# A change to a kernel

A Trainium2 kernel in raw Bass. Each change is traced through the code before it is run; then its result is given, and at the end why.

## The inputs

From the reference program:

~~~python
kernel_name = 'mk_seq_preln_d1_jaxref_r4_d07f15'
_drawn_inputs = setup_inputs
def setup_inputs(seed: int=0):
    np.random.seed(seed)
    _w = jnp.asarray
    def _L0_attn_setup():
        import jax, jax.numpy as jnp
        import numpy as np
        D_MODEL = 256
        NUM_HEADS = 16
        D_HEAD = 64
        N_CTX = 512
        BATCH = 2
        SEQ = 512
        NEG = 10000000000.0
        key = jax.random.key(seed)
        kx, kk, kq, kv, ko = jax.random.split(key, 5)
        s = 1.0 / np.sqrt(D_MODEL)
        x = jax.random.normal(kx, (BATCH, SEQ, D_MODEL), dtype=jnp.float32)
        W_K = jax.random.normal(kk, (NUM_HEADS, D_HEAD, D_MODEL), dtype=jnp.float32) * s
        W_Q = jax.random.normal(kq, (NUM_HEADS, D_HEAD, D_MODEL), dtype=jnp.float32) * s
        W_V = jax.random.normal(kv, (NUM_HEADS, D_HEAD, D_MODEL), dtype=jnp.float32) * s
        W_O = jax.random.normal(ko, (D_MODEL, D_HEAD * NUM_HEADS), dtype=jnp.float32) * s
        return {'x': x, 'W_K': W_K, 'W_Q': W_Q, 'W_V': W_V, 'W_O': W_O}
    _L0_attn_in = _L0_attn_setup()
    def _L0_ffn_setup():
        import jax, jax.numpy as jnp
        import numpy as np
        NUM_EXPERTS = 8
        TOP_K = 2
        D_MODEL = 256
        EXPERT_CAP = 128
        B, S = (4, 512)
        key = jax.random.key(seed)
        ks = jax.random.split(key, 4)
        scale = 1.0 / np.sqrt(D_MODEL)
        x = jax.random.normal(ks[0], (B, S, D_MODEL), dtype=jnp.float32)
        gate_w = jax.random.normal(ks[1], (D_MODEL, NUM_EXPERTS), dtype=jnp.float32) * scale
        w1 = jax.random.normal(ks[2], (NUM_EXPERTS, D_MODEL, EXPERT_CAP), dtype=jnp.float32) * scale
        b1 = jnp.zeros((NUM_EXPERTS, EXPERT_CAP), dtype=jnp.float32)
        w2 = jax.random.normal(ks[3], (NUM_EXPERTS, EXPERT_CAP, D_MODEL), dtype=jnp.float32) * (1.0 / np.sqrt(EXPERT_CAP))
        b2 = jnp.zeros((NUM_EXPERTS, D_MODEL), dtype=jnp.float32)
        return {'x': x, 'gate_w': gate_w, 'w1': w1, 'b1': b1, 'w2': w2, 'b2': b2}
    _L0_ffn_in = _L0_ffn_setup()
    _d = {'L0_attn_x': _L0_attn_in['x'], 'L0_attn_W_K': _L0_attn_in['W_K'], 'L0_attn_W_Q': _L0_attn_in['W_Q'], 'L0_attn_W_V': _L0_attn_in['W_V'], 'L0_attn_W_O': _L0_attn_in['W_O'], 'L0_ffn_gate_w': _L0_ffn_in['gate_w'], 'L0_ffn_w1': _L0_ffn_in['w1'], 'L0_ffn_b1': _L0_ffn_in['b1'], 'L0_ffn_w2': _L0_ffn_in['w2'], 'L0_ffn_b2': _L0_ffn_in['b2']}
    _x0 = _d['L0_attn_x']
    _d['L0_attn_x'] = jax.random.normal(jax.random.fold_in(jax.random.key(seed), 1), (8, 512, 256), dtype=_x0.dtype)
    del _x0
    return _d
def setup_inputs(seed=0):
    import zlib
    import numpy as np
    out = dict(_drawn_inputs(seed))
    spreads = {'L0_ffn_b1': (0.0, 0.1), 'L0_ffn_b2': (0.0, 0.1)}
    factors = {}
    for name, (base, spread) in spreads.items():
        noise = np.random.default_rng([zlib.crc32(name.encode()), seed]).standard_normal(out[name].shape)
        drawn = base * np.exp(spread * noise) if base else spread * noise
        out[name] = jnp.asarray(drawn.astype(out[name].dtype))
    for name, factor in factors.items():
        out[name] = (out[name] * factor).astype(out[name].dtype)
    return out
~~~

## The kernel

This version passes the check below. Parts that the changes do not touch are left out, as marked.

~~~python
from contextlib import ExitStack
import concourse.bass as bass
from concourse import mybir
ALU = mybir.AluOpType
ACT = mybir.ActivationFunctionType
AX = mybir.AxisListType
F32 = mybir.dt.float32
F32R = mybir.dt.float32r
P = 128
BANK = 512
NEG = 10000000000.0
EPS = 1e-5
EULER = 2.718281828459045
FLT_MAX = 3.4028234e38
def span(start, size):
    return bass.ds(start, size)
def wait(eng, sem, b, per_batch, k):
    if isinstance(b, int):
        if b * per_batch + k > 0:
            eng.wait_ge(sem, b * per_batch + k)
    else:
        eng.wait_ge(sem, b * per_batch + k)
def wait_alone(eng, sem, b, per_batch, k, passed):
    wait(eng, sem, b, per_batch, k)
    if not isinstance(b, int):
        eng.sem_inc(passed, 1)
def build_layer(nc, x, wq_t, wk_t, wv_t, wo_t, gate_w, w1, b1_t, w2, b2, out):
    NB, SEQ, D = x.shape
    F = wq_t.shape[1]
    NE, _, CAP = w1.shape
    DH = 64
    NH = F // DH
    NPAIR = NH // 2
    NT = SEQ // P
    NC = D // P
    NG = F // P
    HALF = NPAIR // 2
    SCALE = DH ** -0.5
    SW = P * NT * (NT + 1) // 2
    WSZ = NC * F
    assert SEQ == BANK and CAP == P and NC * F == NG * D == NE * NC * CAP == NE * D
    assert NT == 4 and NPAIR == 8 and NC == 2 and NB % 2 == 0 and NE == 8
    S_AT = [P * t * (t + 1) // 2 for t in range(NT)]
    PT_AT = {0: 0, 1: 512, 3: 896, 2: 1024}
    PT_UNITS = [((0,), 512), ((1, 3), 512), ((2,), 256)]
    SC_UNITS = [((3,), (0,)), ((2,), (0,)), ((1, 0), (0, 256))]
    AUX = 14
    K_V1, K_O1, K_XNT, K_V0, K_O0 = (0, 3, 4, 5), (1, 2), (6, 7), (8, 11, 12, 13), (9, 10)
    def aux_k(b, k):
        if isinstance(b, int) and b == 0 and 0 <= k < 4:
            return 6 + (k == 3)
        return 4 + k - (1 if isinstance(b, int) and b == NB - 1 and k > 8 else 0)
    aux_o1_last = AUX * (NB - 1) + aux_k(NB - 1, K_O0[1]) + 1
    aux_moe = aux_o1_last + 2
    with ExitStack() as ctx:
        def sb(name, shape, dt=F32):
            return ctx.enter_context(nc.sbuf_tensor(name, shape, dt))
        def bank(name):
            return ctx.enter_context(nc.psum_tensor(name, [P, BANK], F32))
        def sem(name):
            return ctx.enter_context(nc.semaphore(name))
# ... lines 62 to 64 left out
        xn = sb("xn", [P, NT, D])
# ... lines 66 to 93 left out
        before = sb("before", [P, NE, NE])
# ... lines 95 to 100 left out
        def w_part(i, part):
            return w_split[:, (2 * i + part) * WSZ:(2 * i + part + 1) * WSZ]
# ... lines 103 to 120 left out
        aux_bank = bank("aux_bank")
        sc_bank = [bank(f"sc_bank{i}") for i in range(3)]
        pt_bank = [bank(f"pt_bank{i}") for i in range(2)]
        z_bank = bank("z_bank")
# ... lines 125 to 142 left out
        xn_ready = sem("xn_ready")
        aux_ready, aux_free = sem("aux_ready"), sem("aux_free")
# ... lines 145 to 150 left out
        sc_masked = sem("sc_masked")
# ... lines 152 to 155 left out
        pt_copied = sem("pt_copied")
        z_ready = sem("z_ready")
        z_hi, z_lo = sem("z_hi"), sem("z_lo")
# ... lines 159 to 173 left out
        gates_hi, gates_lo = sem("gates_hi"), sem("gates_lo")
        pick_ready = sem("pick_ready")
        moe_w_hi, moe_w_lo = sem("moe_w_hi"), sem("moe_w_lo")
        res_ready = sem("res_ready")
        zero_set = sem("zero_set")
# ... lines 179 to 181 left out
        XNT_SLOTS = [(3, 1), (4, 0)]
        V0_SLOTS = [(4, 1), (6, 0), (6, 1), (7, 0)]
        O0_SLOTS = [(5, 0), (5, 1)]
        STATS_SLOT, NORM_SLOT = (0, 0), (1, 0)
        MOE_STATS_SLOT = (4, 1)
        GATES_SLOT, W1_SLOT, W2_SLOT = (3, 1), (6, 0), (7, 0)
        LOGIT_SLOT, LOGIT_BACK_SLOT, SELECT_SLOT = (4, 1), (6, 0), (7, 1)
        def after(slot):
            p, ab = slot
            return (p, 1) if ab == 0 else (p + 1, 0)
        XNT_EXPERTS = [1, 2]
        LOGITS_AT, LOGIT_BACK_AT, SELT_AT = 3, 3, 7
        GATES_AT, SELECT_AT = 5, 6
        ROUTE = 12
        ROUTE_HEAD, ROUTE_GATES, ROUTE_COMPARE, ROUTE_SELECT = 2, 5, 6, 10
        def wait_z_used(eng, b, p):
            if p >= 0:
                wait(eng, aux_ready, b, AUX, aux_k(b, (K_O1 if p < HALF else K_O0)[1]) + 1)
            elif isinstance(b, int):
                wait(eng, aux_ready, b - 1, AUX, aux_k(b - 1, K_O0[1]) + 1)
            else:
                wait(eng, aux_ready, b, AUX, aux_k(b, K_O0[1]) + 1 - AUX)
        block = ctx.enter_context(nc.Block())
        def batches(eng, body):
            with eng.Fori(1, NB - 2, 2) as i:
                body(i, 1)
                body(i + 1, 0)
        def x_tiles(b, t, n):
            return x_sb[:, span(b * (NT * D) + t * D, n * D)]
        w_raw = [buf[:, :, 0:WSZ // 2] for buf in (pt_sb[:, 0], pt_sb[:, 1], s_sb, pt_sb[:, 1])]
        start_bank = [aux_bank, z_bank]
        @block.sync
        def _(sp):
            sp.dma_start(x_tiles(0, 0, NT).rearrange("p (t d) -> p t d", t=NT),
                         x[0].rearrange("(t p) d -> p t d", p=P)).then_inc(d_x0, 16)
            weights = [w.rearrange("(c p) f -> p c f", p=P) for w in (wk_t, wq_t, wv_t)]
            for i in range(3):
                sp.dma_start(w_raw[i], weights[i]).then_inc(d_w[i], 16)
            sp.dma_start(x_tiles(1, 0, NT).rearrange("p (t d) -> p t d", t=NT),
                         x[1].rearrange("(t p) d -> p t d", p=P)).then_inc(d_x1, 16)
            sp.wait_ge(w_lo, 2)
            for c in range(2):
                sp.dma_start(w_raw[3][:, c, :].rearrange("p (g d) -> p g d", g=NG // 2),
                             wo_t[c * (F // 2):(c + 1) * (F // 2), :].rearrange("(g p) d -> p g d", p=P))\
                  .then_inc(d_w[3], 16)
            sp.dma_start(b1_sb[:, :], b1_t).then_inc(d_small, 16)
            sp.wait_ge(const_set, 7)
            sp.dma_start(gate_raw[:, :, 0:NE], gate_w.rearrange("(c p) e -> p c e", p=P)).then_inc(d_small, 16)
            def duplicate(b, per, k, buf):
                wait_alone(sp, kq_lo, b, 2 * per, 2 * k + 1, passed)
                wait(sp, d_dup, b, 32 * per, 32 * k)
                for head, (src, dst) in enumerate(((0, 64), (64, 0))):
                    sp.dma_start(k_dup[dst:dst + 64, buf, head, :, :].bitcast(F32),
                                 k_dup[src:src + 64, buf, head, :, :].bitcast(F32)).then_inc(d_dup, 16)
            def batch(b, first_pair=1, last_pair=NPAIR):
                for p in range(first_pair, last_pair + 1):
                    duplicate(b, NPAIR, p, p % 2)
            duplicate(0, 0, 0, 0)
            batch(0, last_pair=1)
            for b in range(2, NB):
                sp.dma_start(x_tiles(b, 0, NT).rearrange("p (t d) -> p t d", t=NT),
                             x[b].rearrange("(t p) d -> p t d", p=P)).then_inc(d_x, 16)
            batch(0, first_pair=2)
            batches(sp, lambda b, q: batch(b))
            batch(NB - 1, last_pair=NPAIR - 2)
            sp.wait_ge(z_ready, NPAIR * (NB - 1) + HALF)
            for a in range(NT):
                sp.dma_start(w1_raw[:, a, :].rearrange("p (e c h) -> p e c h", e=2, c=NC),
                             w1[2 * a:2 * a + 2].rearrange("e (c p) h -> p e c h", p=P)).then_inc(d_w1, 16)
            sp.wait_ge(zero_set, 1)
            for t in range(NT):
                sp.dma_start(b2_raw[32 * t:32 * t + NE, :], b2).then_inc(d_b2, 16)
            batch(NB - 1, NPAIR - 1, NPAIR - 1)
            sp.wait_ge(moe_w_lo, 1)
            for a in range(NT):
                sp.dma_start(w1_raw[:, a, :].rearrange("p (e d) -> p e d", e=2),
                             w2[2 * a:2 * a + 2].rearrange("e p d -> p e d")).then_inc(d_w2, 16)
            with sp.Fori(0, NB) as m:
                sp.wait_ge(res_ready, 2 * m + 2)
                sp.dma_start(out[span(m, 1)].rearrange("b (t p) d -> p (b t) d", p=P),
                             x_tiles(m, 0, NT).rearrange("p (t d) -> p t d", t=NT)).then_inc(d_out, 16)
            sp.wait_ge(d_out, 16 * NB)
        @block.gpsimd
        def _(pool):
            pool.memset(minus_half[:, :], -0.5).then_inc(const_set, 1)
            pool.memset(euler[:, :], EULER).then_inc(const_set, 1)
            pool.memset(ident[:, :], 0.0).then_inc(const_set, 1)
            pool.memset(mask[:, :], 0.0).then_inc(const_set, 1)
            pool.memset(before[:, :, :], 1.0).then_inc(const_set, 1)
            pool.memset(sel_pad[:, :, :], 0.0).then_inc(const_set, 1)
            pool.memset(gate_raw[:, :, :], 0.0).then_inc(const_set, 1)
            pool.wait_ge(const_set, 7)
            pool.affine_select(out=ident[:, :], in_=ident[:, :], compare_op=ALU.not_equal, fill=1.0,
                               base=0, pattern=[[-1, P]], channel_multiplier=1).then_inc(const_set, 1)
            pool.affine_select(out=mask[:, SEQ - P:SEQ], in_=mask[:, SEQ - P:SEQ], compare_op=ALU.is_ge,
                               fill=-NEG, base=0, pattern=[[-1, P]], channel_multiplier=1).then_inc(const_set, 1)
            pool.affine_select(out=before[:, :, :], in_=before[:, :, :], compare_op=ALU.is_ge, fill=0.0,
                               base=-1, pattern=[[1, NE], [-1, NE]], channel_multiplier=0).then_inc(const_set, 1)
            def rsqrt(c, k):
                wait_alone(pool, ln_step, c, 2, 2 * k + 2, passed)
                pool.tensor_scalar(var_eps[:, :], bn_mv[:, :, 1], EPS, None, ALU.add).then_inc(pool_step, 1)
                wait(pool, pool_step, c, 1, k + 1)
                pool.tensor_tensor(rstd[:, :], var_eps[:, :], minus_half[:, :], ALU.pow).then_inc(rstd_ready, 1)
            def rsqrt_moe(c, k):
                b = c + k
                wait_alone(pool, ln_moe_step, c, 2, 2 * k + 2, passed)
                pool.tensor_scalar(var_moe[:, :], mv_moe[:, :, 1], EPS, None, ALU.add)\
                    .then_inc(moe_pool_step, 1)
                wait(pool, moe_pool_step, c, 2, 2 * k + 1)
                pool.tensor_tensor(rstd_moe[:, span(b * NT, NT)], var_moe[:, :], minus_half[:, :], ALU.pow)\
                    .then_inc(moe_pool_step, 1)
                wait(pool, moe_pool_step, c, 2, 2 * k + 2)
                wait(pool, mean_moe_ready, c, 1, k + 1)
                pool.tensor_tensor(shift_moe[:, span(b * NT, NT)], mean_moe[:, :], rstd_moe[:, span(b * NT, NT)],
                                   ALU.mult).then_inc(rstd_moe_ready, 1)
            def route_exp_part(m, k):
                wait(pool, route_step, m, ROUTE, ROUTE * k + ROUTE_HEAD)
                pool.tensor_tensor(gate[:, :, :].rearrange("p t e -> p (t e)"), euler[:, :],
                                   logit[:, :, :].rearrange("p t e -> p (t e)"), ALU.pow).then_inc(route_exp, 1)
            def batch(b, q):
                rsqrt(b, 1)
                rsqrt_moe(b, -1)
            rsqrt(0, 0)
            for i in (2, 3):
                pool.wait_ge(w_hi, i + 1)
                pool.tensor_tensor(w_part(i, 1).rearrange("p (c f) -> p c f", c=2), w_raw[i],
                                   w_part(i, 0).rearrange("p (c f) -> p c f", c=2).bitcast(F32), ALU.subtract)\
                    .then_inc(vo_lo, 1)
            rsqrt(0, 1)
            batches(pool, batch)
            pool.wait_ge(aux_ready, AUX * (NB - 1) + aux_k(NB - 1, K_XNT[1]) + 1)
            pool.memset(b2_raw, 0.0).then_inc(zero_set, 1)
            rsqrt_moe(NB - 1, -1)
            route_exp_part(0, 0)
            for count, src, hi, lo in ((2, w1_raw, w_part(1, 0).rearrange("p (a n) -> p a n", a=NT),
                                        w_part(1, 1).rearrange("p (a n) -> p a n", a=NT)),
                                       (3, b2_raw, b2s[0], b2s[1])):
                pool.wait_ge(moe_w_hi, count)
                pool.tensor_tensor(lo, src, hi.bitcast(F32), ALU.subtract).then_inc(moe_w_lo, 1)
            rsqrt_moe(NB, -1)
            route_exp_part(0, 1)
            batches(pool, lambda m, q: route_exp_part(m, 1))
        @block.scalar
        def _(act):
            def weight_hi(i, src, dst, landed, count, done):
                act.wait_ge(landed, count)
                act.activation(dst, src, ACT.Copy).then_inc(done, 1)
            def attention_weight_hi(i, count=16):
                weight_hi(i, w_raw[i], w_part(i, 0).rearrange("p (c f) -> p c f", c=2), d_w[i], count, w_hi)
            def xnt_hi(b, per, k, u, buf, bank=aux_bank):
                wait(act, aux_ready, b, per, k + 1)
                act.activation(xnT[:, buf, 0, u, :], bank[:, :], ACT.Copy).then_inc(xn_hi, 1)
            def v_unit(b, k, half, t):
                wait(act, aux_ready, b, AUX, aux_k(b, k) + 1)
                v_copy(half, t, aux_bank)
            def first_v_unit(t):
                act.wait_ge(aux_ready, NC + t + 1)
                v_copy(0, t, start_bank[t % 2])
            def v_copy(half, t, bank):
                act.activation(v_sb[:, t, half * SEQ:(half + 1) * SEQ], bank[:, :], ACT.Copy)\
                   .then_inc(aux_free, 1)
            def k_hi(b, p, buf):
                wait(act, kq_ready, b, 2 * NPAIR, 2 * p + 1)
                wait(act, d_dup, b, 32 * NPAIR, 32 * (p - 1))
                for head in range(2):
                    r = slice(64 * head, 64 * head + 64)
                    last = act.activation(k_dup[r, buf, head, 0, :], kq_bank[r, :], ACT.Copy)
                last.then_inc(kq_hi, 1)
            def q_hi(b, p, buf):
                wait(act, kq_ready, b, 2 * NPAIR, 2 * p + 2)
                for head in range(2):
                    r = slice(64 * head, 64 * head + 64)
                    last = act.activation(q_stk[r, buf, head, :], kq_bank[r, :], ACT.Copy)
                last.then_inc(kq_hi, 1)
            def exps(b, h, order):
                for t in order:
                    wait(act, sc_masked, b, 4 * NH, 4 * h + NT - t)
                    s = s_sb[:, h % 2, S_AT[t]:S_AT[t] + P * (t + 1)]
                    act.activation(s, s, ACT.Exp, bias=neg_max[:, h % 2, t:t + 1], scale=-1.0,
                                   accum_out=row_sum[:, h % 2, t:t + 1]).then_inc(exp_done, 1)
            def pt_copy(b, h, unit):
                n = 3 * h + unit
                wait(act, pt_ready, b, 3 * NH, n + 1)
                tiles, width = PT_UNITS[unit]
                at = PT_AT[tiles[0]]
                pair = h // 2
                if unit == 0:
                    wait(act, z_ready, b, NPAIR, pair - 1)
                act.activation(pt_sb[:, pair % 2, h % 2, at:at + width], pt_bank[n % 2][:, 0:width], ACT.Copy)\
                   .then_inc(pt_copied, 1)
            def z_part(b, p):
                wait(act, z_ready, b, NPAIR, p + 1)
                wait_z_used(act, b, p)
                act.activation(zT[:, 0, p % HALF, :], z_bank[:, :], ACT.Copy).then_inc(z_hi, 1)
            def normalise_moe(c, k, aux, ka, tiles=range(NT)):
                wait(act, norm_step, c, 1, k + 1)
                wait(act, aux_ready, *aux, ka)
                for t in tiles:
                    last = act.activation(xn[:, t, :], x_tiles(c + k, t, 1), ACT.Identity,
# ... lines 381 to 383 left out
            def batch(b, q, first=False, last=False):
                for p in range(NPAIR):
                    for ab in range(2):
                        h = 2 * p + ab
                        slot = (p, ab)
                        if ab == 0 and not (first and p < 2):
                            z_part(b, p - 2)
                        if not (last and p == NPAIR - 1):
                            (k_hi if ab == 0 else q_hi)(b, p + 1, (p + 1) % 2)
                        for half, slots, ks in ((1, V1_SLOTS, K_V1), (0, V0_SLOTS, K_V0)):
                            for t in range(NT):
                                skip = last and half == 0
                                if slot == after(slots[t]) and not skip:
                                    v_unit(b, ks[t], half, t)
                        for u in range(NC):
                            if slot == after(XNT_SLOTS[u]):
                                xnt_hi(b, AUX, aux_k(b, K_XNT[u]), u, 1 - q)
                        if last and slot == after(LOGIT_SLOT):
                            logitT_copy(0, 0, aux_bank)
                        has_prev = not (first and h == 0)
                        if ab == 1:
                            exps(b, h, (3,))
                        if first and h == 3:
                            act.wait_ge(vo_lo, 2)
                        if has_prev:
                            pt_copy(b, h - 1, 0)
                        if ab == 0:
                            exps(b, h, (3,))
                        exps(b, h, (2,))
                        if has_prev:
                            pt_copy(b, h - 1, 1)
                        exps(b, h, (1, 0))
                        if has_prev:
                            pt_copy(b, h - 1, 2)
                        if first and h == 0:
                            for t in (2, 3):
                                first_v_unit(t)
                            attention_weight_hi(3, 32)
                        if last and slot == NORM_SLOT:
                            normalise_moe(0, 0, (b, AUX), aux_k(0, K_XNT[1]) + 1 - AUX)
                        if last:
                            prepare_experts(slot)
            def prepare_experts(slot):
                if slot == GATES_SLOT:
                    weight_hi(2, gate_raw[:, :, :], gates_w[:, 0], d_small, 32, gates_hi)
                    for t in range(NT):
                        r = slice(32 * t, 32 * t + 32)
                        last = act.activation(pick[r, :], ident[r, 32 * t:32 * t + NE], ACT.Copy)
                    last.then_inc(pick_ready, 1)
                if slot == W1_SLOT:
                    weight_hi(0, w1_raw, w_part(0, 0).rearrange("p (a n) -> p a n", a=NT), d_w1, 16 * NT, moe_w_hi)
# ... lines 435 to 437 left out
                if slot == W2_SLOT:
                    weight_hi(1, w1_raw, w_part(1, 0).rearrange("p (a n) -> p a n", a=NT), d_w2, 16 * NT, moe_w_hi)
                    weight_hi(2, b2_raw, b2s[0], d_b2, 16 * NT, moe_w_hi)
            def logitT_copy(m, k, bank):
                wait(act, route_ready, m, 3, 3 * k + 1)
                act.activation(logitT, bank[0:32, :], ACT.Copy).then_inc(logitT_ready, 1)
            attention_weight_hi(0)
            for u in range(NC):
                xnt_hi(0, 0, u, u, 0, start_bank[u])
            attention_weight_hi(1)
            attention_weight_hi(2)
            k_hi(0, 0, 0)
            q_hi(0, 0, 0)
            for t in range(2):
                first_v_unit(t)
            batch(0, 0, first=True)
            batches(act, lambda b, q: batch(b, q))
            batch(NB - 1, 1, last=True)
            z_part(NB, -2)
            for unit in range(3):
                pt_copy(NB, -1, unit)
            z_part(NB, -1)
            def selT_copy(m, k, q):
                wait(act, route_ready, m, 3, 3 * k + 3)
                for t in range(NT):
                    act.activation(selT[q][32 * t:32 * t + 32, t * P:(t + 1) * P],
                                   route_bank[32 * t:32 * t + 32, 0:P], ACT.Copy).then_inc(selT_ready, 1)
            def experts(m, q, last=False):
                for e in range(NE):
                    wait(act, up_ready, m, NE, e + 1)
                    wait(act, h_sel_ready, m, NE, e - 1)
                    act.activation(h_sb[e % 2], up_bank[e % 2][:, :], ACT.Gelu, bias=b1_sb[:, e:e + 1])\
                       .then_inc(h_ready, 1)
                    if not last and e == 0:
                        normalise_moe(m, 1, (m, 2), aux_moe, (0, 1))
                    wait(act, h_sel_ready, m, NE, e + 1)
                    wait(act, y_ready, m, NE, e - 1)
                    act.activation(h_hi[e % 2], h_sel[e % 2], ACT.Copy).then_inc(h_hi_ready, 1)
                    if not last and e == 0:
                        normalise_moe(m, 1, (m, 2), aux_moe, (2, 3))
                    if not last and e in XNT_EXPERTS:
                        u = XNT_EXPERTS.index(e)
                        xnt_hi(m, 2, aux_moe + u, u, 1 - q)
                    if not last and e == LOGITS_AT:
                        logitT_copy(m, 1, route_bank)
                    if not last and e == SELT_AT:
                        selT_copy(m, 1, 1 - q)
            selT_copy(0, 0, 0)
            experts(0, 0)
            batches(act, lambda m, q: experts(m, q))
            experts(NB - 1, 1, last=True)
        @block.vector
        def _(dve):
            def weight_lo(src, hi, dst, ready, count, done):
                dve.wait_ge(ready, count)
                dve.tensor_tensor(dst, src, hi.bitcast(F32), ALU.subtract).then_inc(done, 1)
            def stats(c, k, b):
                for t in range(NT):
                    last = dve.bn_stats(bn_parts[:, t, :], x_tiles(b, t, 1))
                last.then_inc(ln_step, 1)
                wait_alone(dve, ln_step, c, 2, 2 * k + 1, passed)
                for t in range(NT):
                    last = dve.bn_aggr(bn_mv[:, t, :], bn_parts[:, t, :])
                last.then_inc(ln_step, 1)
            def stats_moe(c, k):
                b = c + k
                if isinstance(b, int):
                    dve.wait_ge(rstd_moe_ready, b)
                for t in range(NT):
                    last = dve.bn_stats(bn_parts[:, t, :], x_tiles(b, t, 1))
                last.then_inc(ln_moe_step, 1)
                wait_alone(dve, ln_moe_step, c, 2, 2 * k + 1, passed)
                for t in range(NT):
                    last = dve.bn_aggr(mv_moe[:, t, :], bn_parts[:, t, :])
                last.then_inc(ln_moe_step, 1)
                wait(dve, ln_moe_step, c, 2, 2 * k + 2)
                dve.tensor_scalar(mean_moe[:, :], mv_moe[:, :, 0], -1.0, None, ALU.mult)\
                   .then_inc(mean_moe_ready, 1)
# ... lines 516 to 522 left out
            def normalise(c, k, b, aux, ka):
                wait(dve, rstd_ready, c, 1, k + 1)
                wait(dve, aux_ready, *aux, ka)
                for t in range(NT):
                    last = dve.tensor_scalar(xn[:, t, :], x_tiles(b, t, 1), bn_mv[:, t, 0:1],
                                             rstd[:, t:t + 1], ALU.subtract, ALU.mult)
                last.then_inc(xn_ready, 1)
            def xnt_lo(c, k, u, buf, bank=aux_bank):
                wait(dve, xn_hi, c, 2, 2 * k + u + 1)
                dve.tensor_tensor(xnT[:, buf, 1, u, :], bank[:, :], xnT[:, buf, 0, u, :].bitcast(F32),
                                  ALU.subtract).then_inc(aux_free, 1)
            def k_lo(b, p, buf):
                wait(dve, kq_hi, b, 2 * NPAIR, 2 * p + 1)
                for head in range(2):
                    r = slice(64 * head, 64 * head + 64)
                    last = dve.tensor_tensor(k_dup[r, buf, head, 1, :], kq_bank[r, :],
                                             k_dup[r, buf, head, 0, :].bitcast(F32), ALU.subtract)
                last.then_inc(kq_lo, 1)
            def q_lo(b, p, buf):
                wait(dve, kq_hi, b, 2 * NPAIR, 2 * p + 2)
                for head in range(2):
                    r = slice(64 * head, 64 * head + 64)
# ... lines 545 to 548 left out
            def mask_and_max(b, h):
                wait(dve, pt_ready, b, 3 * NH, 3 * (h - 1))
                for unit, (tiles, cols) in enumerate(SC_UNITS):
                    wait_alone(dve, sc_ready, b, 3 * NH, 3 * h + unit + 1, passed)
                    for t, at in zip(tiles, cols):
                        n = P * (t + 1)
                        dve.tensor_tensor_reduce(
                            out=s_sb[:, h % 2, S_AT[t]:S_AT[t] + n], in0=sc_bank[unit][:, at:at + n],
                            in1=mask[:, SEQ - n:SEQ], scale=-SCALE, scalar=FLT_MAX, op0=ALU.add, op1=ALU.min,
                            accum_out=neg_max[:, h % 2, t:t + 1]).then_inc(sc_masked, 1)
            def divide(b, h):
                for i, (lo_t, hi_t) in enumerate(((2, 4), (0, 2))):
                    wait(dve, exp_done, b, 4 * NH, 4 * h + 2 * i + 2)
                    dve.reciprocal(row_inv[:, h % 2, lo_t:hi_t], row_sum[:, h % 2, lo_t:hi_t]).then_inc(inv_done, 1)
                    wait(dve, inv_done, b, 2 * NH, 2 * h + i + 1)
                    for t in (hi_t - 1, lo_t):
                        s = s_sb[:, h % 2, S_AT[t]:S_AT[t] + P * (t + 1)]
                        last = dve.tensor_scalar(s, s, row_inv[:, h % 2, t:t + 1], None, ALU.mult)
                    last.then_inc(p_ready, 1)
            def z_part(b, p):
                wait(dve, z_hi, b, NPAIR, p + 1)
                dve.tensor_tensor(zT[:, 1, p % HALF, :], z_bank[:, :], zT[:, 0, p % HALF, :].bitcast(F32),
                                  ALU.subtract).then_inc(z_lo, 1)
            def add_output(b, k, b_x, u):
                wait(dve, aux_ready, b, AUX, aux_k(b, k) + 1)
                dve.tensor_tensor(x_tiles(b_x, 2 * u, 2), x_tiles(b_x, 2 * u, 2), aux_bank[:, :], ALU.add)\
                   .then_inc(aux_free, 1)
            def linker(m, k, first):
                step = [first]
                def link(ins):
                    step[0] += 1
                    ins.then_inc(route_step, 1)
                    wait(dve, route_step, m, ROUTE, ROUTE * k + step[0])
                return link, step
            def route_head(m, k, bank):
                link, step = linker(m, k, 0)
                lg = bank[:, 0:P].rearrange("p (t e) -> p t e", t=NT)[:, :, 0:NE]
# ... lines 586 to 618 left out
            def batch(b, q, first=False, last=False):
                for p in range(NPAIR):
                    for ab in range(2):
                        h = 2 * p + ab
                        slot = (p, ab)
                        for slots, ks, b_x in ((O1_SLOTS, K_O1, b - 1), (O0_SLOTS, K_O0, b)):
                            for u in range(2):
                                if slot == after(slots[u]) and not (first and slots == O1_SLOTS):
                                    add_output(b, ks[u], b_x, u)
                        if ab == 0 and not (first and p < 2):
                            z_part(b, p - 2)
                        mask_and_max(b, h)
                        for u in range(NC):
                            if slot == after(XNT_SLOTS[u]):
                                xnt_lo(b, 1, u, 1 - q)
                        if not (last and p == NPAIR - 1):
                            (k_lo if ab == 0 else q_lo)(b, p + 1, (p + 1) % 2)
                        divide(b, h)
                        if slot == STATS_SLOT and not last:
                            if first:
                                dve.wait_ge(d_x1, 16)
                            stats(b, 1, b + 1)
                        if slot == NORM_SLOT and not last:
                            normalise(b, 1, b + 1, (b, AUX), aux_k(0, K_XNT[1]) + 1 - AUX)
                        if slot == NORM_SLOT and last:
                            norm_factors(0, 0)
                        if slot == MOE_STATS_SLOT and first:
                            dve.wait_ge(d_x, 16 * (NB - 2))
                        if slot == MOE_STATS_SLOT and not first:
                            stats_moe(b, -1)
                        if last:
                            prepare_experts(slot)
            def prepare_experts(slot):
                if slot == GATES_SLOT:
                    weight_lo(gate_raw[:, :, :], gates_w[:, 0], gates_w[:, 1], gates_hi, 1, gates_lo)
                if slot == W1_SLOT:
                    weight_lo(w1_raw, w_part(0, 0).rearrange("p (a n) -> p a n", a=NT),
                              w_part(0, 1).rearrange("p (a n) -> p a n", a=NT), moe_w_hi, 1, moe_w_lo)
                if slot == after(LOGIT_BACK_SLOT):
                    route_head(0, 0, aux_bank)
                if slot == SELECT_SLOT:
                    gates(0, 0)
                    compare(0, 0)
                    select(0, 0, 0)
            dve.wait_ge(d_x0, 16)
            stats(0, 0, 0)
            normalise(0, 0, 0, (0, 0), 0)
            for u in range(NC):
                xnt_lo(0, 0, u, 0, start_bank[u])
            for i in range(2):
                weight_lo(w_raw[i], w_part(i, 0).rearrange("p (c f) -> p c f", c=2),
                          w_part(i, 1).rearrange("p (c f) -> p c f", c=2), w_hi, i + 1, w_lo)
            k_lo(0, 0, 0)
            q_lo(0, 0, 0)
            dve.wait_ge(vo_lo, 1)
            dve.wait_ge(const_set, 10)
            batch(0, 0, first=True)
            batches(dve, lambda b, q: batch(b, q))
            batch(NB - 1, 1, last=True)
            z_part(NB, -2)
            z_part(NB, -1)
            for u in range(2):
                dve.wait_ge(aux_ready, aux_o1_last + u + 1)
                dve.tensor_tensor(x_tiles(NB - 1, 2 * u, 2), x_tiles(NB - 1, 2 * u, 2), aux_bank[:, :], ALU.add)\
                   .then_inc(aux_free, 1)
            def result(m, q, k=0, tiles=range(NT)):
                wait(dve, y_ready, m, NE, NE * (k + 1))
                for t in tiles:
                    last = dve.scalar_tensor_tensor(
                        x_tiles(m + k, t, 1), y_bank[t // 2][:, (t % 2) * D:(t % 2) * D + D],
                        tok_w[:, q, t:t + 1], x_tiles(m + k, t, 1), ALU.mult, ALU.add)
                    if t % 2 == 1:
                        last.then_inc(res_ready, 1)
            def experts(m, q, first=False, last=False):
                if not last:
                    norm_factors(m, 1)
                for e in range(NE):
                    if not last and e == XNT_EXPERTS[0] + 1:
                        xnt_lo(m, NB + 1, 0, 1 - q)
                    if not last and e == XNT_EXPERTS[1] + 1:
                        xnt_lo(m, NB + 1, 1, 1 - q)
                    if not last and e == LOGIT_BACK_AT + 1:
                        route_head(m, 1, route_bank)
                    wait(dve, h_ready, m, NE, e + 1)
                    wait(dve, mask_ready, m, NE, e + 1)
                    wait(dve, h_hi_ready, m, NE, e - 1)
                    dve.tensor_tensor(h_sel[e % 2], h_sb[e % 2], mask_bank[e % 2][:, :], ALU.mult)\
                       .then_inc(h_sel_ready, 1)
                    if not first and e == 0:
                        result(m, 1 - q, -1, (0, 1))
                    if first and e == 1:
                        dve.wait_ge(aux_free, aux_moe)
                        stats_moe(NB, -1)
                    if not last and e == SELECT_AT:
                        compare(m, 1)
                    wait(dve, h_hi_ready, m, NE, e + 1)
                    dve.tensor_tensor(h_lo[e % 2], h_sel[e % 2], h_hi[e % 2].bitcast(F32), ALU.subtract)\
                       .then_inc(h_lo_ready, 1)
                    if not first and e == 0:
                        result(m, 1 - q, -1, (2, 3))
                    if not last and e == GATES_AT:
                        gates(m, 1)
                    if not last and e == SELECT_AT:
                        select(m, 1, 1 - q)
            experts(0, 0, first=True)
            batches(dve, lambda m, q: experts(m, q))
            experts(NB - 1, 1, last=True)
            result(NB - 1, 1)
        @block.tensor
        def _(pe):
            def split_product(out_ap, pairs):
                terms = [(s[i], v[j]) for s, v in pairs for i, j in ((0, 0), (0, 1), (1, 0))]
                for n, (s, v) in enumerate(terms):
                    last = pe.matmul(out_ap, s, v, start=(n == 0), stop=(n == len(terms) - 1))
                return last
            def k_or_q(b, p, w, unit, buf, cols):
                wait(pe, kq_lo, b, 2 * NPAIR, 2 * p + unit)
                split_product(kq_bank[:, :],
                              [([w[r][:, c, cols * P:(cols + 1) * P] for r in range(2)],
                                [xnT[:, buf, r, c, :] for r in range(2)]) for c in range(NC)]).then_inc(kq_ready, 1)
            def v_unit(b, k, half, t, buf):
                wait_aux(b, k)
                v_product(half, t, buf, aux_bank)
            def v_product(half, t, buf, bank):
                split_product(bank[:, :],
                              [([xnT[:, buf, r, c, t * P:(t + 1) * P] for r in range(2)],
                                [wv[r][:, c, half * SEQ:(half + 1) * SEQ] for r in range(2)]) for c in range(NC)])\
                    .then_inc(aux_ready, 1)
            def wait_aux(b, k):
                wait(pe, aux_free, b, AUX, aux_k(b, k))
            def xnt_unit(u, bank=aux_bank):
                for t in range(NT):
                    last = pe.transpose(bank[:, t * P:(t + 1) * P], xn[:, t, u * P:(u + 1) * P], ident[:, :])
                last.then_inc(aux_ready, 1)
            def output_unit(u, half):
                for t in (2 * u, 2 * u + 1):
                    last = split_product(aux_bank[:, (t % 2) * D:(t % 2) * D + D],
                                         [([zT[:, r, g, t * P:(t + 1) * P] for r in range(2)],
                                           [wo[r][:, half * HALF + g, :] for r in range(2)]) for g in range(HALF)])
                last.then_inc(aux_ready, 1)
            def scores(b, h):
                p, head = h // 2, h % 2
                if head == 0:
                    wait(pe, kq_lo, b, 2 * NPAIR, 2 * p + 2)
                    wait(pe, d_dup, b, 32 * NPAIR, 32 * (p + 1))
                for unit, (tiles, cols) in enumerate(SC_UNITS):
                    wait(pe, sc_masked, b, 4 * NH, 4 * (h - 1) + (1, 2, 4)[unit])
                    for t, at in zip(tiles, cols):
                        n = P * (t + 1)
                        for part in range(2):
                            last = pe.matmul(sc_bank[unit][:, at:at + n],
                                             q_stk[:, p % 2, head, t * P:(t + 1) * P],
                                             k_dup[:, p % 2, head, part, 0:n], start=(part == 0), stop=(part == 1))
                    last.then_inc(sc_ready, 1)
            def transposes(b, h, units):
                wait(pe, p_ready, b, 2 * NH, 2 * (h + 1))
                for unit in units:
                    n = 3 * h + unit
                    wait(pe, pt_copied, b, 3 * NH, n - 1)
                    at = 0
                    for j in PT_UNITS[unit][0]:
                        for t in range(j, NT):
                            col = S_AT[t] + j * P
                            last = pe.transpose(pt_bank[n % 2][:, at:at + P], s_sb[:, h % 2, col:col + P], ident[:, :])
                            at += P
                    last.then_inc(pt_ready, 1)
            def head_outputs(b, p, keys):
                wait(pe, pt_copied, b, 3 * NH, 6 * p + 4 if keys[0] == 0 else 6 * p + 6)
                if keys[0] == 0:
                    wait(pe, z_lo, b, NPAIR, p)
                    if p == 0:
                        wait(pe, aux_free, b, AUX, 6 if isinstance(b, int) and b == 0 else 4)
                    if p == HALF:
                        wait_aux(b, K_V1[3] + 1)
                for j in keys:
                    for head in range(2):
                        n = SEQ - j * P
                        f = (2 * p + head) % NH * DH
                        last = pe.matmul(z_bank[64 * head:64 * head + 64, j * P:SEQ], v_sb[:, j, f:f + DH],
                                         pt_sb[:, p % 2, head, PT_AT[j]:PT_AT[j] + n],
                                         start=(j == 0), stop=(j == NT - 1))
                if keys[-1] == NT - 1:
                    last.then_inc(z_ready, 1)
            def logitT_unit(m, k, buf, bank):
                split_product(bank[0:32, :], [([gates_w[:, r, c, :] for r in range(2)],
                                               [xnT[:, buf, r, c, :] for r in range(2)])
                                              for c in range(NC)]).then_inc(route_ready, 1)
            def logit_unit(m, k, bank):
                wait_alone(pe, logitT_ready, m, 1, k + 1, passed)
                for t in range(NT):
                    last = pe.transpose(bank[:, 32 * t:32 * t + 32], logitT[:, t * P:(t + 1) * P], ident[0:32, 0:32])
                last.then_inc(route_ready, 1)
            def selT_unit(m, k):
                wait(pe, route_step, m, ROUTE, ROUTE * k + ROUTE_SELECT)
                pe.transpose(route_bank[:, 0:P], sel_pad[:, :, :].rearrange("p t e -> p (t e)"), ident[:, :])\
                  .then_inc(route_ready, 1)
            def up(m, e, q):
                wait(pe, h_ready, m, NE, e - 1)
                split_product(up_bank[e % 2][:, :],
                              [([w1s[r][:, e, c, :] for r in range(2)],
                                [xnT[:, q, r, c, :] for r in range(2)]) for c in range(NC)]).then_inc(up_ready, 1)
            def mask_unit(m, e, q):
                if e == 0:
                    wait(pe, selT_ready, m, NT, NT)
                wait(pe, h_sel_ready, m, NE, e - 1)
                pe.matmul(mask_bank[e % 2][:, :], pick[:, e:e + 1].broadcast_to([P, P]), selT[q],
                          start=True, stop=True).then_inc(mask_ready, 1)
            def down(m, e, q):
                wait(pe, h_lo_ready, m, NE, e + 1)
                for t in range(NT):
                    y = y_bank[t // 2][:, (t % 2) * D:(t % 2) * D + D]
                    if e == 0:
                        if t % 2 == 0:
                            wait(pe, res_ready, m, 2, t // 2 - 1)
                        for r in range(2):
                            pe.matmul(y, selT[q][:, t * P:(t + 1) * P], b2s[r], start=(t % 2 == 0 and r == 0), stop=False)
                    h = [h_hi[e % 2][:, t * P:(t + 1) * P], h_lo[e % 2][:, t * P:(t + 1) * P]]
                    for i, j in ((0, 0), (0, 1), (1, 0)):
                        last = pe.matmul(y, h[i], w2s[j][:, e % NE, :], start=False,
                                         stop=(e % NE == NE - 1 and t % 2 == 1 and i == 1))
                last.then_inc(y_ready, 1)
            def experts(m, q, first=False, last=False):
                for e in range(NE):
                    if not (first and e == 0):
                        up(m, e, q)
                    mask_unit(m, e, q)
                    if not last and e == LOGITS_AT:
                        wait(pe, aux_free, m, 2, aux_moe + 2)
                        logitT_unit(m, 1, 1 - q, route_bank)
                    if not (first and e == 0):
                        down(m, e - 1, q if e > 0 else 1 - q)
                    if not last and e == SELT_AT:
                        selT_unit(m, 1)
                    if not last and e == LOGIT_BACK_AT:
                        logit_unit(m, 1, route_bank)
                    if not last and e in XNT_EXPERTS:
                        u = XNT_EXPERTS.index(e)
                        wait(pe, xn_ready, m, 1, NB + 2)
                        wait(pe, aux_free, m, 2, aux_moe + u)
                        xnt_unit(u)
            def batch(b, q, first=False, last=False):
                for p in range(NPAIR):
                    for ab in range(2):
                        h = 2 * p + ab
                        slot = (p, ab)
                        scores(b, h)
                        if first and h == 0:
                            for t in (2, 3):
                                pe.wait_ge(aux_free, t + 1)
                                v_product(0, t, 0, start_bank[t % 2])
                        if not (first and h == 0):
                            transposes(b, h - 1, (0, 1))
                        if ab == 1 and not (first and p == 0):
                            head_outputs(b, p - 1, (1, 2, 3))
                        for half, slots, ks in ((1, V1_SLOTS, K_V1), (0, V0_SLOTS, K_V0)):
                            for t in range(NT):
                                skip = last and half == 0
                                if slot == slots[t] and not skip:
                                    v_unit(b, ks[t], half, t, 1 - q if half == 0 else q)
                        if not (first and h == 0):
                            transposes(b, h - 1, (2,))
                        if ab == 0 and not (first and p == 0):
                            head_outputs(b, p - 1, (0,))
                        for u in range(NC):
                            if slot == XNT_SLOTS[u]:
                                wait(pe, xn_ready, b, 1, 2)
                                wait_aux(b, K_XNT[u])
                                xnt_unit(u)
                        if last and slot == LOGIT_SLOT:
                            pe.wait_ge(gates_lo, 1)
                            wait_aux(b, K_V0[0])
                            logitT_unit(0, 0, 0, aux_bank)
                        if last and slot == O0_SLOTS[0]:
                            pe.wait_ge(logitT_ready, 1)
                        for half, slots, ks in ((1, O1_SLOTS, K_O1), (0, O0_SLOTS, K_O0)):
                            for u in range(2):
                                if slot == slots[u] and not (first and half == 1):
                                    if first and u == 0:
                                        pe.wait_ge(vo_lo, 2)
                                    wait(pe, z_lo, b, NPAIR, HALF * (1 - half))
                                    wait_aux(b, ks[u])
                                    output_unit(u, half)
                        if last and slot == LOGIT_BACK_SLOT:
                            pe.wait_ge(aux_free, aux_o1_last)
                            logit_unit(0, 0, aux_bank)
                        pair = p + 1 + ab
                        if not (last and pair >= NPAIR):
                            k_or_q(b, pair, (wq, wk)[ab], 1 - ab, q if pair < NPAIR else 1 - q, pair % NPAIR)
            pe.wait_ge(const_set, 8)
            pe.wait_ge(xn_ready, 1)
            for u in range(NC):
                xnt_unit(u, start_bank[u])
            pe.wait_ge(aux_free, NC)
            pe.wait_ge(w_lo, 1)
            k_or_q(0, 0, wk, 0, 0, 0)
            pe.wait_ge(w_lo, 2)
            k_or_q(0, 0, wq, 1, 0, 0)
            pe.wait_ge(vo_lo, 1)
            for t in range(2):
                v_product(0, t, 0, start_bank[t])
            k_or_q(0, 1, wk, 0, 0, 1)
            batch(0, 0, first=True)
            batches(pe, lambda b, q: batch(b, q))
            batch(NB - 1, 1, last=True)
            pe.wait_ge(moe_w_lo, 1)
            up(0, 0, 0)
            transposes(NB, -1, (0, 1, 2))
            head_outputs(NB, -1, (0,))
            head_outputs(NB, -1, (1, 2, 3))
            pe.wait_ge(sc_masked, 4 * NH * NB)
            pe.wait_ge(pt_copied, 3 * NH * NB)
            pe.wait_ge(moe_w_lo, 3)
            pe.wait_ge(pick_ready, 1)
            selT_unit(0, 0)
            for u in range(2):
                pe.wait_ge(z_lo, NPAIR * NB)
                pe.wait_ge(aux_free, aux_o1_last + u)
                output_unit(u, 1)
            experts(0, 0, first=True)
            batches(pe, lambda m, q: experts(m, q))
            experts(NB - 1, 1, last=True)
            down(NB, -1, 1)
def kernel(L0_attn_x, L0_attn_W_K, L0_attn_W_Q, L0_attn_W_V, L0_attn_W_O, L0_ffn_gate_w,
           L0_ffn_w1, L0_ffn_b1, L0_ffn_w2, L0_ffn_b2):
    import numpy as np
    import concourse.bacc as bacc
    from concourse.bass_utils import run_bass_kernel_spmd
    def rows(w):
        w = np.asarray(w)
        return np.ascontiguousarray(w.reshape(-1, w.shape[-1]).T)
    arrays = {
        "x": np.ascontiguousarray(L0_attn_x),
        "wq_t": rows(L0_attn_W_Q),
        "wk_t": rows(L0_attn_W_K),
        "wv_t": rows(L0_attn_W_V),
        "wo_t": np.ascontiguousarray(np.asarray(L0_attn_W_O).T),
        "gate_w": np.ascontiguousarray(L0_ffn_gate_w),
        "w1": np.ascontiguousarray(L0_ffn_w1),
        "b1_t": np.ascontiguousarray(np.asarray(L0_ffn_b1).T),
# ... lines 958 to 961 left out
    args = {k: nc.dram_tensor(k, a.shape, mybir.dt.from_np(a.dtype), kind="ExternalInput").ap()
            for k, a in arrays.items()}
    y = nc.dram_tensor("y", arrays["x"].shape, F32, kind="ExternalOutput").ap()
# ... lines 965 to 968 left out
~~~

## The check

Each version is built for the chip and then run in the instruction-level simulator with its race detector on. The run must end, and the outputs must be finite and agree with the reference within bounds. A version can fail by a data race, a semaphore race, a deadlock, NaN or inf, wrong values, a read of memory that it has not written, or a refusal by the build. The simulator fills memory that was never written with NaN and refuses most reads of bytes that still belong to an earlier tile.

## Change 1, to the kernel above

~~~diff
--- before.py
+++ after.py
@@ -209,7 +209,7 @@
         def x_tiles(b, t, n):
             return x_sb[:, span(b * (NT * D) + t * D, n * D)]
         w_raw = [buf[:, :, 0:WSZ // 2] for buf in (pt_sb[:, 0], pt_sb[:, 1], s_sb, pt_sb[:, 1])]
-        start_bank = [aux_bank, z_bank]
+        start_bank = end_bank = [aux_bank, z_bank]
         @block.sync
         def _(sp):
             sp.dma_start(x_tiles(0, 0, NT).rearrange("p (t d) -> p t d", t=NT),
@@ -456,7 +456,6 @@
             z_part(NB, -2)
             for unit in range(3):
                 pt_copy(NB, -1, unit)
-            z_part(NB, -1)
             def selT_copy(m, k, q):
                 wait(act, route_ready, m, 3, 3 * k + 3)
                 for t in range(NT):
@@ -483,6 +482,7 @@
                     if not last and e == SELT_AT:
                         selT_copy(m, 1, 1 - q)
             selT_copy(0, 0, 0)
+            z_part(NB, -1)
             experts(0, 0)
             batches(act, lambda m, q: experts(m, q))
             experts(NB - 1, 1, last=True)
@@ -677,10 +677,11 @@
             batch(NB - 1, 1, last=True)
             z_part(NB, -2)
             z_part(NB, -1)
-            for u in range(2):
-                dve.wait_ge(aux_ready, aux_o1_last + u + 1)
-                dve.tensor_tensor(x_tiles(NB - 1, 2 * u, 2), x_tiles(NB - 1, 2 * u, 2), aux_bank[:, :], ALU.add)\
-                   .then_inc(aux_free, 1)
+            def add_last_outputs():
+                for u in range(2):
+                    dve.wait_ge(aux_ready, aux_o1_last + u + 1)
+                    dve.tensor_tensor(x_tiles(NB - 1, 2 * u, 2), x_tiles(NB - 1, 2 * u, 2), end_bank[u][:, :],
+                                      ALU.add).then_inc(aux_free, 1)
             def result(m, q, k=0, tiles=range(NT)):
                 wait(dve, y_ready, m, NE, NE * (k + 1))
                 for t in tiles:
@@ -706,6 +707,8 @@
                        .then_inc(h_sel_ready, 1)
                     if not first and e == 0:
                         result(m, 1 - q, -1, (0, 1))
+                    if first and e == 0:
+                        add_last_outputs()
                     if first and e == 1:
                         dve.wait_ge(aux_free, aux_moe)
                         stats_moe(NB, -1)
@@ -750,9 +753,9 @@
                 for t in range(NT):
                     last = pe.transpose(bank[:, t * P:(t + 1) * P], xn[:, t, u * P:(u + 1) * P], ident[:, :])
                 last.then_inc(aux_ready, 1)
-            def output_unit(u, half):
+            def output_unit(u, half, bank=aux_bank):
                 for t in (2 * u, 2 * u + 1):
-                    last = split_product(aux_bank[:, (t % 2) * D:(t % 2) * D + D],
+                    last = split_product(bank[:, (t % 2) * D:(t % 2) * D + D],
                                          [([zT[:, r, g, t * P:(t + 1) * P] for r in range(2)],
                                            [wo[r][:, half * HALF + g, :] for r in range(2)]) for g in range(HALF)])
                 last.then_inc(aux_ready, 1)
@@ -839,9 +842,12 @@
                 last.then_inc(y_ready, 1)
             def experts(m, q, first=False, last=False):
                 for e in range(NE):
+                    if not (first and e < 2):
+                        up(m, e, q)
+                    if first and e == 1:
+                        pe.wait_ge(aux_free, aux_moe)
                     if not (first and e == 0):
-                        up(m, e, q)
-                    mask_unit(m, e, q)
+                        mask_unit(m, e, q)
                     if not last and e == LOGITS_AT:
                         wait(pe, aux_free, m, 2, aux_moe + 2)
                         logitT_unit(m, 1, 1 - q, route_bank)
@@ -924,16 +930,16 @@
             up(0, 0, 0)
             transposes(NB, -1, (0, 1, 2))
             head_outputs(NB, -1, (0,))
+            pe.wait_ge(sc_masked, 4 * NH * NB)
+            selT_unit(0, 0)
             head_outputs(NB, -1, (1, 2, 3))
-            pe.wait_ge(sc_masked, 4 * NH * NB)
-            pe.wait_ge(pt_copied, 3 * NH * NB)
+            up(0, 1, 0)
+            pe.wait_ge(pick_ready, 1)
+            mask_unit(0, 0, 0)
+            pe.wait_ge(z_lo, NPAIR * NB)
+            for u in range(2):
+                output_unit(u, 1, end_bank[u])
             pe.wait_ge(moe_w_lo, 3)
-            pe.wait_ge(pick_ready, 1)
-            selT_unit(0, 0)
-            for u in range(2):
-                pe.wait_ge(z_lo, NPAIR * NB)
-                pe.wait_ge(aux_free, aux_o1_last + u)
-                output_unit(u, 1)
             experts(0, 0, first=True)
             batches(pe, lambda m, q: experts(m, q))
             experts(NB - 1, 1, last=True)
~~~

### Trace

1. The hunks, in order.
- `end_bank` is a second name for `[aux_bank, z_bank]`.
- ACT: `z_part(NB, -1)` moves behind `selT_copy(0, 0, 0)`.
- DVE: the last two adds become `add_last_outputs`, reading `end_bank[u]`.
- DVE: the call sits in `experts(0, 0, first=True)` at e = 0, after the `h_sel` product.
- PE: `output_unit` takes a bank.
- PE `experts`: when first, `up` is skipped for e < 2 and `mask_unit` for e = 0; at e = 1 `aux_free >= aux_moe` is awaited.
- PE tail: `selT_unit` moves ahead of `head_outputs(1,2,3)`; `up(0,1,0)` and `mask_unit(0,0,0)` come before the outputs; the `pt_copied` wait and the two `aux_free` waits go; `moe_w_lo >= 3` moves behind the outputs.

2. Counts. For the last batch `aux_k(NB-1, 10)` is 4 + 10 - 1 = 13, so `aux_o1_last` = AUX*(NB-1) + 14 and `aux_moe` is two more. The two outputs still raise `aux_ready` twice and the two adds raise `aux_free` twice, so later values such as `aux_moe + u` are unchanged.

3. Does ACT hang with the new order? `selT_copy(0,0,0)` waits `route_ready >= 3`. PE's `selT_unit` now precedes `head_outputs(1,2,3)` and needs `sc_masked >= 4*NH*NB` and `route_step >= 10`; DVE reaches both in the last batch, the select in slot (7,1). Neither needs the moved `z_part`. ACT's three `pt_copy` calls and `z_part(NB,-2)` still come first, so `head_outputs(NB,-1,(0,))` gets `pt_copied` and `z_lo` = NPAIR*NB - 1. Then `z_part` needs `z_ready >= NPAIR*NB`, given by `head_outputs(1,2,3)`, which waits on nothing from ACT beyond the `pt_copy` calls. No cycle there.

4. Next on PE: `up(0,1,0)` has `h_ready >= 0`, no wait. `mask_unit(0,0,0)` needs `pick_ready` (slot (3,1) of the last batch) and `selT_ready >= 4`, from the `selT_copy` of step 3. Then `z_lo >= NPAIR*NB` follows ACT's `z_part` and DVE's `z_part(NB,-1)`, which stands before DVE's `experts`. The outputs then wait on nothing further.

5. DVE at e = 0: `norm_factors(0,1)` (body left out) now runs before the adds. `h_ready >= 1` comes from ACT's Gelu, which needs `up_ready >= 1` from the early `up(0,0,0)`; `mask_ready >= 1` is from step 4. Then `add_last_outputs` waits `aux_ready` at `aux_o1_last + 1` and `+ 2`, both from PE without any further DVE help. ACT meanwhile enters `normalise_moe(0,1,...)`, waiting `norm_step` and `aux_ready >= aux_moe`, also satisfiable. `h_hi_ready >= 1` follows. PE at e = 1 waits `aux_free >= aux_moe`, which the adds raise. The chain ends.

6. Is `aux_bank` free for `output_unit(0, 1, ...)` without its removed wait? The earlier PE line `pe.wait_ge(aux_free, aux_o1_last)` before `logit_unit(0,0,aux_bank)` in slot (6,0) already met that value. `logit_unit` then wrote the bank and `route_head(0,0,aux_bank)` on DVE read it. PE's `selT_unit` waits `route_step >= ROUTE_SELECT` = 10, and the linked DVE steps put the head (2) before that. Both accesses are ordered.

7. Is `z_bank` free for `output_unit(1, 1, ...)`? Its readers are ACT's copy (raises `z_hi`) and DVE's subtraction, which waits `z_hi` and raises `z_lo`. PE waits `z_lo >= NPAIR*NB` once, before both outputs, and that wait also covers `zT`. Each output writes 2 x 256 fp32 columns, exactly the 512 of one bank, with the two groups in sequence, so the second `start` clears only bits of a finished group. The DVE add takes one PSUM and one SBUF input, as the PSUM page of the Trainium skill allows.

8. Who touches `z_bank` afterwards? The aliases `up_bank`, `mask_bank`, `y_bank` and `route_bank` are in left-out lines. All eight PSUM banks are named by attention, so the expert names reuse them. The writers ahead of DVE's second add are `selT_unit` (route), `up(0,0)`, `up(0,1)` and `mask_unit(0,0)`. `mask_unit(0,1)` and `down(0,0)` sit behind `pe.wait_ge(aux_free, aux_moe)`, so `mask_bank[1]` or `y_bank` may be `z_bank` safely. `up_bank[0]` was written before the head outputs already, so it cannot be. `up_bank[1]` or `mask_bank[0]` in `z_bank` would race; the printed lines do not settle it, though the new wait placed exactly before `mask_unit(0,1)` fits `mask_bank[1]`.

9. Is the removed `pt_copied >= 3*NH*NB` lost for banks reusing `pt_bank`? `head_outputs(NB,-1,(1,2,3))` waits 3*NH*NB + 6*(-1) + 6, the same number, ahead of `up(0,1,0)` and everything later. Only `selT_unit` now precedes it; it has the full `sc_masked` wait, which frees any score bank. If `route_bank` were a `pt_bank`, this would be open; unseen.

10. `selT` is now written while `head_outputs(1,2,3)` may still read `v_sb` and `pt_sb`. Could it alias them? `selT_copy` writes only diagonal blocks of 32 rows by 128 columns, while `mask_unit` sums over all 128 rows, so the other blocks must be zeroed earlier. No printed line between the last batch and `selT_copy` does this, so the bytes were taken over during or before the last batch, ahead of this move. The inference is strong, though the zeroing itself is in left-out lines.

11. `h_sel` on DVE used to follow the last adds and now may be written while the outputs read `zT` and `wo`. `mask_ready >= 1` does order it behind all head outputs, since the Trainium skill's tensor-engine page says matmuls complete in program order, which frees `v_sb`, `pt_sb` and `s_sb`. An alias with `zT` is not visible. `h_sb` could already be written before the outputs in the earlier version, so at least that buffer is apart from `zT`. `h_hi` at e = 0 follows `normalise_moe`'s wait on `aux_ready >= aux_moe`.

12. Remaining waits. `moe_w_lo >= 3` is needed by `down` (`w2s`, `b2s`), whose first call is at e = 1, behind it. `up(0,1,0)` needs `w1s`, covered by the earlier `moe_w_lo >= 1`. `stats_moe(NB,-1)` at e = 1 follows the adds at e = 0 and waits `aux_free >= aux_moe`. `xnt_unit(0)` at e = 1 overwrites `aux_bank` behind `aux_free >= aux_moe`. Every expert product is issued once: `up` 0 and 1 outside, 2 to 7 inside; masks 0 outside, 1 to 7 inside.

13. Weighing. No cycle, miscount or lost order shows in the printed lines. The riskiest new access is the output product in `z_bank`, closed before by `pe.wait_ge(z_lo, NPAIR * NB)` and after by `pe.wait_ge(aux_free, aux_moe)`. What remains is a race through an unseen alias (`route_bank`, `up_bank[1]`, `mask_bank[0]`, `h_sel`). The forecast is a pass, with a data race as the alternative.

Verdict before the run: it passes the check (chance of passing: 80 in 100).

### Result

The version failed with a data race.

~~~text
RaceCondition: Single-core race (core 0)
WRITE(xn) without proper synchronization with prior op READ(xn) which is Pool instruction #58, but this WRITE is only synchronized with Pool instructions through #56.
Prior Instruction I-444 :  PL TensorTensor wait:S[moe_w_hi]>=3 out=[dt.float32r@w_split_set+8448:[[16384, 128], [1, 256]]] in=[dt.float32@xn_set+768:[[1024, 128], [1, 256]], dt.float32@w_split_set+8192:[[16384, 128], [1, 256]]] op=AluOpType.subtract  update:S[moe_w_lo]++1
Current Instruction I-2535 : ACT Activation out=[dt.float32@xn_set+768:[[1024, 128], [1, 256]]] in=[dt.float32@x_sb_set+1792:[[8192, 128], [1, 256]], dt.float32@shift_now_set+3:[[4, 128], [1, 1]], dt.float32@rstd_now_set+3:[[4, 128], [1, 1]], 0] func=ActivationFunctionType.Identity  update:S[xn_ready]++1
~~~

## Trying a fix

Prior I-444 is Pool's subtraction behind `moe_w_hi` >= 3; it reads tile 3 of `xn` (offset 768, 256 columns), so that is where `b2_raw` lies, and raises `moe_w_lo` to 3. Current I-2535 is ACT's `normalise_moe` write of that tile. ACT waits there for `norm_step` and `aux_ready` >= `aux_moe`. Before the change, PE waited `moe_w_lo` >= 3 ahead of the outputs that raise `aux_ready`, so the count also carried Pool's read. Moving that wait behind the outputs broke the chain; step 12 named only `down` as needing it. A repair must order the read before the write. A wait in ACT would do too, but PE's wait ahead of the outputs also covers DVE's work after the adds. No other printed place needs it.

~~~diff
--- before.py
+++ after.py
@@ -938,7 +938,7 @@
             mask_unit(0, 0, 0)
             pe.wait_ge(z_lo, NPAIR * NB)
+            pe.wait_ge(moe_w_lo, 3)
             for u in range(2):
                 output_unit(u, 1, end_bank[u])
-            pe.wait_ge(moe_w_lo, 3)
             experts(0, 0, first=True)
             batches(pe, lambda m, q: experts(m, q))
~~~

`aux_ready` reaches `aux_moe` only after `moe_w_lo` is 3, so ACT's write follows Pool's read. No count changes. The wait can end: Pool's two subtractions need ACT's conversions at slot (7,0), the loads and `route_step` of the last batch, none of which needs these outputs. `selT_unit`, the head outputs and the first mask keep their new places. The risk left is an unseen alias used later in the experts, which the first race may have hidden. Chance of passing: 86 in 100.

The patched version passed the check.

The run confirms the chain from `moe_w_lo` through PE and `aux_ready` to ACT, but the patched version was not run on a chip. The patch cures the fault by putting the one misplaced line back before the outputs. It gives up their overlap with Pool's two subtractions, which the outputs themselves do not read. The rest of the change stays, and no other printed place is shown to need mending.

## Why change 1 failed

The deciding rule is that a wait on a semaphore orders an engine after a third engine's work only where the raising engine had passed a wait that covers that work before the raising instruction; otherwise another chain has to order it. That engines are independent processors, and that unsynchronised access to the same memory is a real hazard, comes from the architecture page of the Trainium skill.

Before the change, PE's wait for the full count of three, one from DVE and two from Pool, protected these lines. ACT's own increments of the high-part semaphore only let DVE and Pool start. A chip could overwrite `b2_raw` before or during the read and corrupt `b2s[1]`; whether timing ever allows it was not tried.

The trace in hindsight. Step 12 stopped too early at a sentence that is true in itself: "`moe_w_lo >= 3` is needed by `down` (`w2s`, `b2s`)". It did not ask which later `aux_ready` waiters relied on the moved wait. Step 5 looked straight at such a waiter, ACT's `normalise_moe`, but tested only whether its wait was satisfiable. Step 13's "No cycle, miscount or lost order shows in the printed lines" was therefore false, and its list of possible aliases leaves out `b2_raw`.

The definition of `b2_raw` is left out, yet a printed hint exists. Pool waits for `aux_ready` at `AUX * (NB - 1) + aux_k(NB - 1, K_XNT[1]) + 1`, the end of the last batch's transposes out of `xn`, before `pool.memset(b2_raw, 0.0)`. That points to `xn` storage, which ACT rewrites at e = 0.

The buffers doubted in steps 8, 9 and 11 are the same in the patched version, and the checker reported no race on them there.

To carry over. When a wait ahead of an instruction that increments a semaphore is removed, or moved behind it, list every engine that waits on that semaphore and check what each had inherited from that wait, including reads of staging data laid in a buffer that is rewritten next.
